# A change to a kernel

A Trainium2 kernel in raw Bass. Each change is traced through the code before it is run; then its result is given, and at the end why.

## The inputs

From the reference program:

~~~python
kernel_name = 'mk_adj_preln_d1_adj_1024_094b8a'
_drawn_inputs = setup_inputs
def setup_inputs(seed: int = 0):
    np.random.seed(seed)
    _w = jnp.asarray
    def _rec_inputs():
        import jax
        import jax.numpy as jnp
        _gk = jax.random.key(seed)
        x = -0.0002928 + 1 * jax.random.normal(jax.random.fold_in(_gk, 1), (4096, 1024), jnp.float32)
        _a = jax.random.bernoulli(jax.random.fold_in(_gk, 2), 0.00390625, (4096, 4096))
        _a = jnp.logical_or(_a, jnp.swapaxes(_a, -1, -2))
        _a = jnp.logical_or(_a, jnp.eye(4096, dtype=bool))
        _af = _a.astype(jnp.float32)
        adj = _af
        return x, adj
    x, adj = _rec_inputs()
    def _L0_gnn_setup():
        import jax, jax.numpy as jnp
        import numpy as np
        N = 4096
        D_IN = 1024
        H = 16
        DH = D_IN // H
        ALPHA = 0.2
        MASK_VAL = -65500.0
        key = jax.random.key(seed)
        ks = jax.random.split(key, 7)
        x = jax.random.normal(ks[0], (N, D_IN), dtype=jnp.float32)
        adj = jax.random.randint(ks[1], (N, N), 0, 2).astype(jnp.float32)
        s = 1.0 / np.sqrt(D_IN)
        W_seq = jax.random.normal(ks[2], (D_IN, D_IN), dtype=jnp.float32) * s
        a1 = jax.random.normal(ks[3], (DH,), dtype=jnp.float32) / np.sqrt(DH)
        a2 = jax.random.normal(ks[4], (DH,), dtype=jnp.float32) / np.sqrt(DH)
        W_out = jax.random.normal(ks[5], (D_IN, D_IN), dtype=jnp.float32) * s
        b_out = jax.random.normal(ks[6], (D_IN,), dtype=jnp.float32) * 0.01
        return {'x': x, 'adj': adj, 'W_seq': W_seq, 'a1': a1, 'a2': a2, 'W_out': W_out, 'b_out': b_out}
    _L0_gnn_all = _L0_gnn_setup()
    _L0_gnn_in = {k: v for k, v in _L0_gnn_all.items() if k in ('W_seq', 'a1', 'a2', 'W_out', 'b_out', )}
    del _L0_gnn_all
    return {
        "x": x,
        "adj": adj,
        "L0_gnn_W_seq": _L0_gnn_in["W_seq"],
        "L0_gnn_a1": _L0_gnn_in["a1"],
        "L0_gnn_a2": _L0_gnn_in["a2"],
        "L0_gnn_W_out": _L0_gnn_in["W_out"],
        "L0_gnn_b_out": _L0_gnn_in["b_out"],
    }
def setup_inputs(seed=0):
    import zlib
    import numpy as np
    out = dict(_drawn_inputs(seed))
    spreads = {}
    factors = {'L0_gnn_a1': 3.409, 'L0_gnn_b_out': 6.555}
    for name, (base, spread) in spreads.items():
        noise = np.random.default_rng([zlib.crc32(name.encode()), seed]).standard_normal(out[name].shape)
        drawn = base * np.exp(spread * noise) if base else spread * noise
        out[name] = jnp.asarray(drawn.astype(out[name].dtype))
    for name, factor in factors.items():
        out[name] = (out[name] * factor).astype(out[name].dtype)
    return out
~~~

## The kernel

This version passes the check below. Parts that the changes do not touch are left out, as marked.

~~~python
from contextlib import ExitStack
import concourse.bass as bass
from concourse import mybir
F32 = mybir.dt.float32
F16 = mybir.dt.float16
BF16 = mybir.dt.bfloat16
F8 = mybir.dt.float8e4
U8 = mybir.dt.uint8
I8 = mybir.dt.int8
U32 = mybir.dt.uint32
ALU = mybir.AluOpType
ACT = mybir.ActivationFunctionType
AX_X = mybir.AxisListType.X
RMAX = bass.bass_isa.ReduceOp.max
P = 128
# ... lines 16 to 20 left out
X_SCALE = 64.0
W_SCALE = 1024.0
E_SCALE = 64.0
def build(nc, x, adj, w_seq, a1, a2, w_out, b_out, out):
    N, D = x.shape
    DH = a1.shape[0]
    H = D // DH
    T = N // P
    K = D // P
    BANK = 512
    NY = D // BANK
    Q = 4
    QJ = T // Q
    IG = 8
    GI = IG * P
    NG = T // IG
    J = 4
    C = T // J
    M1_SLOTS, M0_SLOTS = 4, 2
    DC = DH + 1
    NV = 4 * DC
# ... lines 42 to 44 left out
    assert T % IG == 0 and QT * NG == T and NV <= BANK
    seq_d = nc.dram_tensor("seq_by_head", (H, P, T, DH), F32, kind="Internal").ap()
    pack_d = nc.dram_tensor("pack_by_head", (H, P, PK), F32, kind="Internal").ap()
    arow_d = nc.dram_tensor("a_by_head", (H, N), F32, kind="Internal").ap()
    hid_d = nc.dram_tensor("hidden", (N, D), F32, kind="Internal").ap()
    def tools(ctx):
# ... lines 51 to 59 stand in the diff
                    sp.wait_ge(lo_made, k - slots + 1)
                sp.dma_start(stage[:, s, :], dram[k * P:(k + 1) * P, :]).then_inc(loaded[s], 16)
            if act:
                act.wait_ge(loaded[s], 16 * (k // slots + 1))
                act.activation(whi[:, k, :], stage[:, s, :], ACT.Copy, scale=W_SCALE).then_inc(hi_made, 1)
            if dve:
                dve.wait_ge(hi_made, k + 1)
                dve.scalar_tensor_tensor(wlo[:, k, :], stage[:, s, :], W_SCALE, whi[:, k, :], ALU.mult,
                                         ALU.subtract).then_inc(lo_made, 1)
# ... lines 69 to 73 left out
    def identity(pool, tile, zeroed, made):
        pool.memset(tile[:], 0.0).then_inc(zeroed, 1)
        pool.wait_ge(zeroed, 1)
        pool.affine_select(out=tile[:], in_=tile[:], compare_op=ALU.not_equal, fill=1.0, base=0,
                           pattern=[[-1, P]], channel_multiplier=1).then_inc(made, 1)
    def project(adjT, A, B):
        with ExitStack() as ctx:
            sb, ps, sem = tools(ctx)
            whi = sb("w_seq_hi", [P, K, D], F16)
            wlo = sb("w_seq_lo", [P, K, D], F16)
            x_in = sb("x_in", [P, D], F32)
            xn = sb("xn", [P, D], F32)
            hT = sb("hT", [P, 2, 2, K, P], F16)
# ... lines 87 to 89 left out
            ident = sb("ident", [P, P], F32)
# ... lines 91 to 98 left out
            y_ps = ps("y_ps", [P, 2, D], F32)
            adj_ps = ps("adj_ps", [P, 2, QJ, P], BF16)
            w_loaded = [sem(f"w_loaded{n}") for n in range(Q)]
            whi_made, wlo_made = sem("whi_made"), sem("wlo_made")
            hi_made = sem("hT_hi_made")
            a12_loaded = sem("a12_loaded")
            x_loaded = sem("x_loaded")
# ... lines 106 to 108 left out
            zeroed, zeroed16 = sem("zeroed"), sem("zeroed16")
            ident_made = sem("ident_made")
# ... lines 111 to 118 left out
            hT_made = sem("hT_made")
            y_done = sem("y_done")
            seq_made = sem("seq_made")
            seq_stored = sem("seq_stored")
            prod_made = sem("prod_made")
            score_made = sem("score_made")
            block = ctx.enter_context(nc.Block())
            @block.sync
            def _(sp):
                sp.dma_start(x_in[:], x[0:P, :]).then_inc(x_loaded, 16)
# ... lines 129 to 142 left out
            def _(pool):
                identity(pool, ident, zeroed, ident_made)
                identity(pool, ident16, zeroed16, ident_made)
            @block.vector
            def _(dve):
# ... lines 148 to 168 left out
                def take_lo(t, s):
                    for n in range(2):
                        ks = slice(n * K // 2, (n + 1) * K // 2)
                        dve.wait_ge(hi_made, 2 * t + n + 1)
                        dve.scalar_tensor_tensor(hT[:, s, 1, ks, :], xT_ps[:, ks, :], 0.0, hT[:, s, 0, ks, :],
                                                 ALU.max, ALU.subtract).then_inc(hT_made, 1)
# ... lines 175 to 198 left out
            def _(act):
# ... lines 200 to 202 left out
                def take_h(t, s):
                    act.wait_ge(y_done, t + 1)
                    for n in range(2):
                        act.wait_ge(xT_done, 2 * t + n + 2)
                        act.activation(hT[:, s, 0, n * K // 2:(n + 1) * K // 2, :],
                                       xT_ps[:, n * K // 2:(n + 1) * K // 2, :], ACT.Relu
                                       ).then_inc(hi_made, 1)
# ... lines 210 to 231 left out
            def _(pe):
# ... lines 233 to 251 left out
                with pe.Fori(0, T // 2) as tp:
                    for s in range(2):
# ... lines 254 to 265 left out
                        i.then_inc(y_done, 1)
    def factors(A, B):
        with ExitStack() as ctx:
            sb, ps, sem = tools(ctx)
            ident = sb("ident_f", [P, P], F32)
# ... lines 271 to 280 left out
            zeroed, ident_made = sem("zeroed_f"), sem("ident_made_f")
# ... lines 282 to 286 left out
            block = ctx.enter_context(nc.Block())
            @block.gpsimd
            def _(pool):
                identity(pool, ident, zeroed, ident_made)
                pool.wait_ge(top_made, 1)
                pool.partition_all_reduce(bmax[:], top[:], P, RMAX).then_inc(bmax_made, 1)
            @block.vector
            def _(dve):
# ... lines 295 to 297 left out
                dve.tensor_scalar(pack[:, :, 0:T], heads_first(B), -1.0, None, ALU.mult).then_inc(pack_made, 1)
                dve.wait_ge(bmax_made, 1)
                wide = bmax[:].unsqueeze(2).to_broadcast([P, H, T])
                dve.tensor_tensor(diff[:], heads_first(B), wide, ALU.subtract).then_inc(args_made, 1)
                dve.tensor_tensor(z[:], heads_first(A), wide, ALU.add).then_inc(args_made, 1)
                dve.wait_ge(args_made, 2)
                dve.tensor_scalar(zlo[:], z[:], 0.0, 1.0 - ALPHA, ALU.min, ALU.mult).then_inc(args_made, 1)
                dve.tensor_scalar(zhi[:], z[:], 0.0, ALPHA - 1.0, ALU.max, ALU.mult).then_inc(args_made, 1)
                dve.wait_ge(e_made, 2)
                for n in range(2):
                    dve.tensor_scalar(pack[:, :, (n + 1) * T:(n + 2) * T], e[:, n, :, :], E_SCALE * LO_SCALE,
                                      None, ALU.mult).then_inc(pack_made, 1)
            @block.tensor
            def _(pe):
                pe.wait_ge(ident_made, 1)
                for g in range(T // 4):
                    if g >= 2:
                        pe.wait_ge(aT_taken, g - 1)
                    for n in range(4):
                        i = pe.transpose(aT_ps[0:H, g % 2, n * P:(n + 1) * P], A[:, 4 * g + n, :], ident[:])
                    i.then_inc(aT_done, 1)
            @block.scalar
            def _(act):
                for g in range(T // 4):
                    act.wait_ge(aT_done, g + 1)
                    act.activation(aT[:, g * BANK:(g + 1) * BANK], aT_ps[0:H, g % 2, :], ACT.Copy
                                   ).then_inc(aT_taken, 1)
                act.wait_ge(args_made, 4)
                act.activation(e[:, 0], diff[:], ACT.Exp).then_inc(e_made, 1)
                act.activation(e[:, 1], diff[:], ACT.Exp, scale=ALPHA).then_inc(e_made, 1)
                F = pack[:, :, 3 * T:5 * T].rearrange("p h (t two) -> p h t two", two=2)
                act.activation(F[:, :, :, 0], zlo[:], ACT.Exp).then_inc(pack_made, 1)
                act.activation(F[:, :, :, 1], zhi[:], ACT.Exp).then_inc(pack_made, 1)
            @block.sync
            def _(sp):
                sp.wait_ge(aT_taken, T // 4)
                sp.dma_start(arow_d, aT[:]).then_inc(stored, 16)
# ... lines 335 to 347 stand in the diff
            lo_part = sb("lo_part", [P, 2, 2, 2, DC], F32)
            side = sb("side", [P, IG, 2, DC], F32)
# ... lines 350 to 355 stand in the diff
            ones_made = sem("ones_made")
            prod_made = sem("prod_v_made")
            hi_made = sem("hi_made")
            vals_made = sem("vals_made")
            above_act = sem("above_act")
            above_dve = sem("above_dve")
            m1_made = sem("m1_made")
            m0_made = sem("m0_made")
            masks_used = sem("masks_used")
            waits_passed = sem("waits_passed")
            acc_done = sem("acc_done")
            lo_taken = sem("lo_taken")
            acc_free = sem("acc_free")
            sides_scaled = sem("sides_scaled")
            both_made = sem("both_made")
# ... lines 371 to 381 stand in the diff
                def load_pack(h, slot):
                    sp.dma_start(pack[:, slot, :], pack_d[bass.ds(h, 1), :, :].rearrange("h p c -> (h p) c")
                                 ).then_inc(pack_loaded[slot], 16)
                def load_arow(h, g, slot):
                    sp.dma_start(arow[:, slot, :], arow_d[bass.ds(h, 1), g * GI:(g + 1) * GI]
                                 .rearrange("h n -> (h n)").partition_broadcast(P)).then_inc(arow_loaded[slot], 16)
                sp.sem_inc(hid_stored, 16)
                load_pack(0, 0)
                load_arow(0, 0, 0)
                for q in range(NG):
                    if q:
                        sp.wait_ge(prod_made, 2 * q)
# ... lines 394 to 419 stand in the diff
                    hs, gs = (s + (g // NG)) % 2, g % NG
                    grp = (2 * hp + s) * NG + g
                    n = grp * C + c
                    act.wait_ge(masks_used, n + 1)
                    if c == 0:
                        act.wait_ge(arow_loaded[gs % 2], 16 * ((2 * hp + s) * (NG // 2) + g // 2 + 1))
                    for j in range(J - ON_DVE[c]):
                        i = act.activation(m1[:, c % M1_SLOTS, j, :].bitcast(I8), arow[:, gs % 2, :], ACT.Sign,
                                           bias=pack[:, hs, c * J + j:c * J + j + 1], scale=-1.0)
                    i.then_inc(above_act, 1)
                def hi(q, slot, qq, e):
# ... lines 431 to 436 stand in the diff
                    for e in range(2):
# ... lines 438 to 456 stand in the diff
                                    act.wait_ge(acc_done, 3 * n + p + 1)
                                else:
                                    act.wait_ge(masks_used, M1_SLOTS + C * (n + 1))
                                act.wait_ge(acc_free, 4 * n + p + 3)
# ... lines 461 to 469 stand in the diff
                    dve.wait_ge(masks_used, n + 1)
                    dve.wait_ge(arow_loaded[gs % 2], 16 * ((2 * hp + s) * (NG // 2) + g // 2 + 1))
                    for j in range(J - ON_DVE[c], J):
                        i = dve.tensor_scalar(m1[:, c % M1_SLOTS, j, :].bitcast(U8), arow[:, gs % 2, :],
                                              pack[:, hs, c * J + j:c * J + j + 1], 255.0, ALU.is_gt, ALU.mult)
# ... lines 475 to 481 stand in the diff
                    m = m1[:, c % M1_SLOTS].bitcast(U32)
                    dve.scalar_tensor_tensor(m, m, TOP_BITS, adj_bits(g, c), ALU.bitwise_xor, ALU.bitwise_and
# ... lines 484 to 490 stand in the diff
                    dve.wait_ge(masks_used, n + 1 + M1_SLOTS - M0_SLOTS)
                    dve.tensor_scalar(m0[:, c % M0_SLOTS].bitcast(U32), m1[:, c % M1_SLOTS].bitcast(U32),
                                      TOP_BITS, 1, ALU.bitwise_and, ALU.logical_shift_right).then_inc(m0_made, 1)
                def prepare(q, slot, qq, e):
                    E = pack[:, slot, (e + 1) * T + qq * QT:(e + 1) * T + (qq + 1) * QT]
                    dve.wait_ge(seq_loaded, 16 * (q + 1))
                    if not isinstance(q, int) or q:
                        dve.wait_ge(vals_made, 2 * q + e - 1)
                    dve.tensor_tensor(prod[:, e], seq1[:], E.unsqueeze(2).to_broadcast([P, QT, DC]), ALU.mult
                                      ).then_inc(prod_made, 1)
                def lo(q, slot, qq, e):
                    v = vals[:, slot, qq * QT:(qq + 1) * QT, e]
                    dve.wait_ge(prod_made, 2 * q + e + 1)
                    dve.wait_ge(hi_made, 2 * q + e + 1)
                    dve.scalar_tensor_tensor(v[:, :, 1, :], v[:, :, 0, :], -LO_SCALE, prod[:, e], ALU.mult, ALU.add
                                             ).then_inc(vals_made, 1)
                def take(n, p):
                    acc4 = acc[:, 2 * p:2 * p + 2, 0:NV].rearrange("p b (m x d) -> p b m x d", m=2, x=2)
                    dve.wait_ge(lo_taken, 4 * n + p + 1)
                    dve.tensor_tensor(side[:, 2 * p:2 * p + 2], lo_part[:, p % 2], acc4[:, :, :, 0, :], ALU.add
                                      ).then_inc(acc_free, 1)
# ... lines 512 to 517 stand in the diff
                for q in range(NG):
                    for e in range(2):
                        prepare(q, 0, q, e)
                    for e in range(2):
                        lo(q, 0, q, e)
                compare(0, 0, 0, 0)
# ... lines 524 to 533 stand in the diff
                                    take(n, p)
                            def scale():
                                F = pack[:, s, 3 * T + 2 * IG * g:3 * T + 2 * IG * (g + 1)]
                                side_m = side[:].rearrange("p b m d -> p (b m) d")
                                dve.wait_ge(acc_free, 4 * n + 8)
                                dve.tensor_tensor(side_m, side_m, F.unsqueeze(2).to_broadcast([P, 2 * IG, DC]),
                                                  ALU.mult).then_inc(sides_scaled, 1)
                            def add():
                                dve.wait_ge(sides_scaled, n + 2)
                                dve.tensor_tensor(both, side[:, :, 0, :], side[:, :, 1, :], ALU.add
                                                  ).then_inc(both_made, 1)
                            def invert():
                                dve.wait_ge(both_made, n + 1)
                                dve.reciprocal(rden[:], both[:, :, DH:DC]).then_inc(rden_made, 1)
                            def divide():
# ... lines 549 to 562 stand in the diff
                            mask0(hp, s, g + 1, 1)
                            scale()
                            mask1(hp, s, g + 1, 2, add)
                            mask0(hp, s, g + 1, 2)
# ... lines 567 to 575 stand in the diff
                            n = (2 * hp + s) * NG + g
                            pe.wait_ge(vals_made, 2 * NG * (2 * hp + s + 1))
                            for c in range(C):
                                pe.wait_ge(m0_made, C * n + c + 1)
                                pe.sem_inc(waits_passed, 1)
                                for t in range(IG):
                                    if c == 0 and t % 2 == 0:
                                        pe.wait_ge(acc_free, 4 * n + t // 2 + 1)
                                        pe.sem_inc(waits_passed, 1)
                                    for j in range(J):
                                        v = vals[:, s, c * J + j].rearrange("p m x d -> p m (x d)")
                                        first, last = c == 0 and j == 0, c == C - 1 and j == J - 1
                                        for m, mask in enumerate((m1, m0)):
                                            slot = c % (M0_SLOTS if m else M1_SLOTS)
                                            i = pe.matmul(acc[:, t, m * 2 * DC:(m + 1) * 2 * DC],
                                                          mask[:, slot, j, t * P:(t + 1) * P], v[:, m, :],
                                                          start=first and m == 0, stop=last and m == 1,
                                                          skip_group_check=True)
# ... lines 594 to 664 stand in the diff
                        pe.wait_ge(y_taken, t + 1)
                        for k in range(K):
                            if k % (K // 2) == 0:
                                pe.wait_ge(hT_made, 2 * t + 2 * k // K + 3)
                            if k == K // 2:
                                turn(t + 1, 1 - s)
                            pe.wait_ge(wlo_made, k + 1)
# ... lines 672 to 732 stand in the diff
            A = inner.enter_context(nc.sbuf_tensor("A", [P, T, H], F32))
# ... lines 734 to 741 stand in the diff
    import concourse.bacc as _bacc
    from concourse import mybir as _mybir
    from concourse.bass_utils import run_bass_kernel_spmd as _run
    nc = _bacc.Bacc("TRN2", target_bir_lowering=False, num_devices=1)
# ... lines 746 to 754 left out
~~~

## The check

Each version is built for the chip and then run in the instruction-level simulator with its race detector on. The run must end, and the outputs must be finite and agree with the reference within bounds. A version can fail by a data race, a semaphore race, a deadlock, NaN or inf, wrong values, a read of memory that it has not written, or a refusal by the build. The simulator fills memory that was never written with NaN and refuses most reads of bytes that still belong to an earlier tile.

## Change 1, to the kernel above

~~~diff
--- before.py
+++ after.py
@@ -51,9 +51,9 @@
         return (lambda name, shape, dt: ctx.enter_context(nc.sbuf_tensor(name, shape, dt)),
                 lambda name, shape, dt: ctx.enter_context(nc.psum_tensor(name, shape, dt)),
                 lambda name: ctx.enter_context(nc.semaphore(name)))
-    def split_weights(sp, act, dve, dram, stage, whi, wlo, loaded, hi_made, lo_made):
+    def split_weights(sp, act, dve, dram, stage, whi, wlo, loaded, hi_made, lo_made, k0=0, k1=K):
         slots = stage.shape[1]
-        for k in range(K):
+        for k in range(k0, k1):
             s = k % slots
             if sp:
                 if k >= slots:
@@ -335,13 +335,14 @@
                 sp.wait_ge(pack_made, 5)
                 sp.dma_start(pack_d.rearrange("h p c -> p h c"), pack[:]).then_inc(stored, 16)
                 sp.wait_ge(stored, 32)
-    def attend(adjT):
+    def attend_and_output(adjT):
         with ExitStack() as ctx:
             sb, ps, sem = tools(ctx)
             arow = sb("arow", [P, 2, GI], F32)
             m1 = sb("m1", [P, M1_SLOTS, J, GI], F8)
             m0 = sb("m0", [P, M0_SLOTS, J, GI], F8)
-            vals = sb("vals", [P, 2, T, 2, 2, DC], F16)
+            vals_flat = sb("vals", [P, 2, T * NV], F16)
+            vals = vals_flat[:].rearrange("p s (t m x d) -> p s t m x d", t=T, m=2, x=2)
             pack = sb("pack_h", [P, 2, PK], F32)
             seq1 = sb("seq1", [P, QT, DC], F32)
             prod = sb("prod_v", [P, 2, QT, DC], F32)
@@ -350,6 +351,25 @@
             both, hid = side[:, :, 0, :], side[:, :, 1, 0:DH]
             rden = sb("rden", [P, IG, 1], F32)
             acc = ps("acc", [P, IG, BANK], F32)
+            ADJ_LOW_READ = 1 + C * (NG * H - 1) + C // 2
+            def row(t, rows, dt):
+                return adjT[:, t:t + rows, :].rearrange("p t n -> p (t n)").bitcast(dt)
+            assert N == 4 * D and K == 8
+            whi = row(0, 4, F16).rearrange("p (k d) -> p k d", k=K)
+            wlo = row(4, 4, F16).rearrange("p (k d) -> p k d", k=K)
+            h_in = row(8, 2, F32).rearrange("p (s d) -> p s d", s=2)
+            x_in = row(10, 2, F32).rearrange("p (s d) -> p s d", s=2)
+            hT = row(12, 2, F16).rearrange("p (s x k n) -> p s x k n", s=2, x=2, k=K)
+            bias = row(14, 1, F32)
+            y = row(16, 1, F32)
+            low = row(17, 1, F32)
+            ex = row(18, 2, F32).rearrange("p (s d) -> p s d", s=2)
+            high = row(20, 1, F32)
+            res = row(21, 2, F32).rearrange("p (s d) -> p s d", s=2)
+            ident = row(23, 1, F32)[:, 0:P]
+            stage = vals_flat[:, 0, 0:8 * D].bitcast(F32).rearrange("p (s d) -> p s d", s=4)
+            hT_ps = acc[:, 0:2, :].rearrange("p b (k n) -> p (b k) n", n=P)
+            y_ps = acc[:, 2:6, :].rearrange("p (s b) c -> p s (b c)", s=2)
             pack_loaded = [sem(f"pack_loaded{n}") for n in range(2)]
             seq_loaded = sem("seq_loaded")
             arow_loaded = [sem(f"arow_loaded{n}") for n in range(2)]
@@ -371,11 +391,28 @@
             rden_made = sem("rden_made")
             hid_made = sem("hid_made")
             hid_stored = sem("hid_stored")
+            w_loaded = [sem(f"w_out_loaded{n}") for n in range(4)]
+            whi_made, wlo_made = sem("w_out_hi_made"), sem("w_out_lo_made")
+            hT_hi_made = sem("hT_hi_made_o")
+            bias_loaded = sem("bias_loaded")
+            h_loaded = [sem(f"h_loaded{n}") for n in range(2)]
+            x_loaded = [sem(f"x_loaded_o{n}") for n in range(2)]
+            zeroed, ident_made = sem("zeroed_o"), sem("ident_made_o")
+            turned = sem("turned")
+            hT_made = sem("hT_made_o")
+            y_done = sem("y_done_o")
+            y_taken = sem("y_taken")
+            low_made, ex_made, high_made = sem("low_made"), sem("ex_made"), sem("high_made")
+            res_made = sem("res_made")
+            out_stored = [sem(f"out_stored{n}") for n in range(2)]
             block = ctx.enter_context(nc.Block())
-            def head(hp, s, ahead):
-                return (2 * hp + s + ahead) % H
             @block.sync
             def _(sp):
+                def load_weights(k0, k1):
+                    split_weights(sp, None, None, w_out, stage, whi, wlo, w_loaded, whi_made, wlo_made, k0, k1)
+                def load_h(t, s):
+                    sp.wait_ge(turned, 2 * t + 2)
+                    sp.dma_start(h_in[:, s, :], hid_d[bass.ts(t % T, P), :]).then_inc(h_loaded[s], 16)
                 def load_seq(h, q):
                     sp.dma_start(seq1[:, :, 0:DH], seq_d[bass.ds(h, 1), :, q * QT:(q + 1) * QT, :]
                                  .rearrange("h p t d -> (h p) t d")).then_inc(seq_loaded, 16)
@@ -394,26 +431,48 @@
                     load_seq(0, q)
                 sp.wait_ge(prod_made, 2 * NG)
                 load_seq(1, 0)
-                with sp.Fori(0, H // 2) as hp:
+                def pair(hp, last):
                     for s in range(2):
                         for g in range(NG):
-                            n = (2 * hp + s) * NG + g
-                            if g == 0:
+                            h = 2 * hp + s
+                            n = h * NG + g
+                            if g == 0 and not (last and s):
                                 sp.wait_ge(sides_scaled, n + 1)
-                                load_pack(head(hp, s, 1), 1 - s)
-                            sp.wait_ge(m1_made, C * n + 1)
-                            load_arow(head(hp, s, (g + 1) // NG), (g + 1) % NG, (g + 1) % 2)
-                            sp.wait_ge(prod_made, 2 * (n + NG + 1))
-                            load_seq(head(hp, s, 1 + (g + 1) // NG), (g + 1) % NG)
+                                load_pack(h + 1, 1 - s)
+                            if not (last and s and g == NG - 1):
+                                sp.wait_ge(m1_made, C * n + 1)
+                                load_arow(h + (g + 1) // NG, (g + 1) % NG, (g + 1) % 2)
+                            if not (last and (s or g == NG - 1)):
+                                sp.wait_ge(prod_made, 2 * (n + NG + 1))
+                                load_seq(h + 1 + (g + 1) // NG, (g + 1) % NG)
+                            if last and s and g == 0:
+                                sp.wait_ge(masks_used, M1_SLOTS + C * NG * (H - 1))
+                                load_weights(0, 4)
+                            if last and s and g == NG - 1:
+                                sp.wait_ge(m1_made, ADJ_LOW_READ)
+                                load_weights(4, K)
+                                sp.wait_ge(hid_stored, 16 * (n - NG + 2))
+                                load_h(0, 0)
+                                load_h(1, 1)
+                                sp.dma_start(bias[:], b_out.partition_broadcast(P)).then_inc(bias_loaded, 16)
                             sp.wait_ge(hid_made, n + 2)
                             sp.dma_start(hid_d[g * GI:(g + 1) * GI, :]
                                          .rearrange("(t p) c -> p t c", p=P)[:, :, bass.ts(2 * hp + s, DH)],
                                          hid).then_inc(hid_stored, 16)
+                with sp.Fori(0, H // 2 - 1) as hp:
+                    pair(hp, False)
+                pair(H // 2 - 1, True)
                 sp.wait_ge(hid_stored, 16 * (H * NG + 1))
-                sp.wait_ge(seq_loaded, 16 * (H * NG + NG + 1))
-                for slot in range(2):
-                    sp.wait_ge(pack_loaded[slot], 16 * (H // 2 + 1 - slot))
-                    sp.wait_ge(arow_loaded[slot], 16 * (H * NG // 2 + 1 - slot))
+                with sp.Fori(0, T // 2) as tp:
+                    for s in range(2):
+                        t = 2 * tp + s
+                        load_h(t + 2, s)
+                        sp.wait_ge(res_made, t + 1)
+                        sp.dma_start(x_in[:, s, :], x[bass.ts(t, P), :]).then_inc(x_loaded[s], 16)
+            @block.gpsimd
+            def _(pool):
+                pool.wait_ge(m1_made, 1 + C * NG * H)
+                identity(pool, ident, zeroed, ident_made)
             @block.scalar
             def _(act):
                 def compare(hp, s, g, c):
@@ -431,6 +490,8 @@
                     act.wait_ge(prod_made, 2 * q + e + 1)
                     act.activation(vals[:, slot, qq * QT:(qq + 1) * QT, e, 0, :], prod[:, e, :, :], ACT.Copy,
                                    scale=1.0 / LO_SCALE).then_inc(hi_made, 1)
+                def split(k0, k1):
+                    split_weights(None, act, None, w_out, stage, whi, wlo, w_loaded, whi_made, wlo_made, k0, k1)
                 act.wait_ge(pack_loaded[0], 16)
                 act.sem_inc(acc_free, 4)
                 for q in range(NG):
@@ -438,19 +499,26 @@
                         hi(q, 0, q, e)
                 for c in range(C // 2):
                     compare(0, 0, 0, c)
-                with act.Fori(0, H // 2) as hp:
+                def pair(hp, last):
                     for s in range(2):
                         for g in range(NG):
                             n = (2 * hp + s) * NG + g
+                            ending = last and s and g == NG - 1
                             for c in range(C // 2, C):
                                 compare(hp, s, g, c)
-                                if c in (C // 2 + 1, C // 2 + 2):
+                                if ending:
+                                    if c == C // 2:
+                                        act.wait_ge(m1_made, ADJ_LOW_READ)
+                                    split(c - C // 2, c - C // 2 + 1)
+                                if c in (C // 2 + 1, C // 2 + 2) and not (last and s):
                                     if g == 0 and c == C // 2 + 1:
                                         act.wait_ge(masks_used, M1_SLOTS + C * n)
                                     hi(n + NG, 1 - s, g, c - C // 2 - 1)
-                            if g == NG - 1:
+                            if ending:
+                                split(C // 2, K)
+                            elif g == NG - 1:
                                 act.wait_ge(pack_loaded[1 - s], 16 * (hp + 1 + s))
-                            for c in range(C // 2 - 1):
+                            for c in range(0 if ending else C // 2 - 1):
                                 compare(hp, s, g + 1, c)
                             for p in range(IG // 2):
                                 if p < IG // 2 - 1:
@@ -461,9 +529,41 @@
                                 acc4 = acc[:, 2 * p:2 * p + 2, 0:NV].rearrange("p b (m x d) -> p b m x d", m=2, x=2)
                                 act.activation(lo_part[:, p % 2], acc4[:, :, :, 1, :], ACT.Copy,
                                                scale=1.0 / LO_SCALE).then_inc(lo_taken, 1)
-                            compare(hp, s, g + 1, C // 2 - 1)
+                            if not ending:
+                                compare(hp, s, g + 1, C // 2 - 1)
+                with act.Fori(0, H // 2 - 1) as hp:
+                    pair(hp, False)
+                pair(H // 2 - 1, True)
+                def take_h(t, s):
+                    act.wait_ge(y_done, t + 1)
+                    for n in range(2):
+                        act.wait_ge(turned, 2 * t + n + 5)
+                        act.activation(hT[:, s, 0, n * K // 2:(n + 1) * K // 2, :],
+                                       hT_ps[:, n * K // 2:(n + 1) * K // 2, :], ACT.Copy, scale=X_SCALE
+                                       ).then_inc(hT_hi_made, 1)
+                for n in range(2):
+                    act.sem_inc(out_stored[n], 16)
+                take_h(0, 0)
+                with act.Fori(0, T // 2) as tp:
+                    for s in range(2):
+                        t = 2 * tp + s
+                        take_h(t + 1, 1 - s)
+                        act.wait_ge(low_made, t + 1)
+                        act.activation(ex[:, s, :], low[:], ACT.Exp).then_inc(ex_made, 1)
+                        act.wait_ge(res_made, t + 3)
+                        act.dma_start(out[bass.ts(t, P), :], res[:, s, :]).then_inc(out_stored[s], 16)
+                for n in range(2):
+                    act.wait_ge(out_stored[n], 16 * (T // 2 + 1))
             @block.vector
             def _(dve):
+                def split(k0, k1):
+                    split_weights(None, None, dve, w_out, stage, whi, wlo, w_loaded, whi_made, wlo_made, k0, k1)
+                def take_lo(t, s):
+                    for n in range(2):
+                        ks = slice(n * K // 2, (n + 1) * K // 2)
+                        dve.wait_ge(hT_hi_made, 2 * t + n + 1)
+                        dve.scalar_tensor_tensor(hT[:, s, 1, ks, :], hT_ps[:, ks, :], X_SCALE, hT[:, s, 0, ks, :],
+                                                 ALU.mult, ALU.subtract).then_inc(hT_made, 1)
                 def compare(hp, s, g, c):
                     hs, gs = (s + (g // NG)) % 2, g % NG
                     n = ((2 * hp + s) * NG + g) * C + c
@@ -475,7 +575,7 @@
                     i.then_inc(above_dve, 1)
                 def adj_bits(g, c):
                     return adjT[:, c * J:(c + 1) * J, (g % NG) * GI:(g % NG + 1) * GI].bitcast(U32)
-                def mask1(hp, s, g, c, between=None):
+                def mask1(hp, s, g, c, between=None, final=False):
                     n = ((2 * hp + s) * NG + g) * C + c
                     dve.wait_ge(above_dve, n + 1)
                     dve.wait_ge(above_act, n + 1)
@@ -484,7 +584,8 @@
                                              ).then_inc(m1_made, 1)
                     if between:
                         between()
-                    compare(hp, s, g + (c + 1) // C, (c + 1) % C)
+                    if not final:
+                        compare(hp, s, g + (c + 1) // C, (c + 1) % C)
                 def mask0(hp, s, g, c):
                     n = ((2 * hp + s) * NG + g) * C + c
                     dve.wait_ge(m1_made, n + 2)
@@ -512,6 +613,9 @@
                 dve.sem_inc(m1_made, 1)
                 dve.sem_inc(sides_scaled, 1)
                 dve.sem_inc(hid_made, 1)
+                dve.sem_inc(hT_made, 2)
+                dve.sem_inc(y_taken, 2)
+                dve.sem_inc(res_made, 2)
                 dve.memset(seq1[:, :, DH:DC], 1.0).then_inc(ones_made, 1)
                 dve.wait_ge(ones_made, 1)
                 dve.wait_ge(pack_loaded[0], 16)
@@ -524,10 +628,11 @@
                 for c in range(C // 2):
                     mask1(0, 0, 0, c)
                     mask0(0, 0, 0, c)
-                with dve.Fori(0, H // 2) as hp:
+                def pair(hp, last):
                     for s in range(2):
                         for g in range(NG):
                             n = (2 * hp + s) * NG + g
+                            ending = last and s and g == NG - 1
                             def take_all():
                                 dve.wait_ge(hid_stored, 16 * (n + 1))
                                 for p in range(IG // 2):
@@ -549,14 +654,28 @@
                                 dve.wait_ge(rden_made, n + 1)
                                 dve.tensor_tensor(hid, both[:, :, 0:DH], rden[:].to_broadcast([P, IG, DH]),
                                                   ALU.mult).then_inc(hid_made, 1)
-                            if g == 0:
+                            if g == 0 and not (last and s):
                                 dve.wait_ge(pack_loaded[1 - s], 16 * (hp + 1 + s))
                             q = n + NG
                             ahead = (lambda: prepare(q, 1 - s, g, 0), lambda: prepare(q, 1 - s, g, 1),
                                      lambda: lo(q, 1 - s, g, 0), lambda: lo(q, 1 - s, g, 1))
+                            if last and s:
+                                ahead = [None] * 4
+                            if ending:
+                                ahead = [lambda k=k: split(k, k + 1) for k in range(4)]
+                                dve.wait_ge(m1_made, ADJ_LOW_READ)
                             for k in range(C // 2):
-                                mask1(hp, s, g, C // 2 + k, ahead[k])
+                                mask1(hp, s, g, C // 2 + k, ahead[k], ending and k == C // 2 - 1)
                                 mask0(hp, s, g, C // 2 + k)
+                            if ending:
+                                split(4, K)
+                                take_all()
+                                take_lo(0, 0)
+                                scale()
+                                add()
+                                invert()
+                                divide()
+                                continue
                             mask1(hp, s, g + 1, 0)
                             mask0(hp, s, g + 1, 0)
                             mask1(hp, s, g + 1, 1, take_all)
@@ -567,9 +686,41 @@
                             invert()
                             mask1(hp, s, g + 1, 3, divide)
                             mask0(hp, s, g + 1, 3)
+                with dve.Fori(0, H // 2 - 1) as hp:
+                    pair(hp, False)
+                pair(H // 2 - 1, True)
+                dve.wait_ge(m1_made, 1 + C * NG * H)
+                dve.wait_ge(bias_loaded, 16)
+                with dve.Fori(0, T // 2) as tp:
+                    for s in range(2):
+                        t = 2 * tp + s
+                        take_lo(t + 1, 1 - s)
+                        dve.wait_ge(y_done, t + 3)
+                        dve.scalar_tensor_tensor(y[:], y_ps[:, s, :], 1.0 / (X_SCALE * W_SCALE), bias[:],
+                                                 ALU.mult, ALU.add).then_inc(y_taken, 1)
+                        dve.wait_ge(y_taken, t + 3)
+                        dve.tensor_scalar(low[:], y[:], 0.0, None, ALU.min).then_inc(low_made, 1)
+                        dve.wait_ge(x_loaded[s], 16 * (tp + 1))
+                        dve.wait_ge(res_made, t + 2)
+                        dve.scalar_tensor_tensor(high[:], y[:], 0.0, x_in[:, s, :], ALU.max, ALU.add
+                                                 ).then_inc(high_made, 1)
+                        dve.wait_ge(ex_made, t + 1)
+                        dve.wait_ge(high_made, t + 1)
+                        dve.wait_ge(out_stored[s], 16 * (tp + 1))
+                        dve.scalar_tensor_tensor(res[:, s, :], ex[:, s, :], -1.0, high[:], ALU.add, ALU.add
+                                                 ).then_inc(res_made, 1)
             @block.tensor
             def _(pe):
+                def turn(t, s):
+                    pe.wait_ge(h_loaded[s], 16 * (t // 2 + 1))
+                    pe.wait_ge(hT_made, 2 * t + 2)
+                    for k in range(K):
+                        i = pe.transpose(hT_ps[:, k, :], h_in[:, s, k * P:(k + 1) * P], ident[:])
+                        if k % (K // 2) == K // 2 - 1:
+                            i.then_inc(turned, 1)
                 pe.sem_inc(masks_used, M1_SLOTS)
+                pe.sem_inc(turned, 4)
+                pe.sem_inc(y_done, 2)
                 with pe.Fori(0, H // 2) as hp:
                     for s in range(2):
                         with pe.Fori(0, NG) as g:
@@ -594,71 +745,10 @@
                                     if c == C - 1 and t % 2 == 1 and t < IG - 1:
                                         i.then_inc(acc_done, 1)
                                 i.then_inc(masks_used, 1)
-                pe.wait_ge(masks_used, M1_SLOTS + C * NG * H)
-                pe.sem_inc(masks_used, C // 2)
-    def output():
-        with ExitStack() as ctx:
-            sb, ps, sem = tools(ctx)
-            whi = sb("w_out_hi", [P, K, D], F16)
-            wlo = sb("w_out_lo", [P, K, D], F16)
-            stage = sb("w_out_stage", [P, 4, D], F32)
-            h_in = sb("h_in", [P, 2, D], F32)
-            x_in = sb("x_in_o", [P, 2, D], F32)
-            bias = sb("bias", [P, D], F32)
-            ident = sb("ident_o", [P, P], F32)
-            hT = sb("hT_o", [P, 2, 2, K, P], F16)
-            y = sb("y", [P, D], F32)
-            low = sb("low", [P, D], F32)
-            ex = sb("ex", [P, 2, D], F32)
-            high = sb("high", [P, D], F32)
-            res = sb("res", [P, 2, D], F32)
-            hT_ps = ps("hT_ps", [P, K, P], F32)
-            y_ps = ps("y_ps_o", [P, 2, D], F32)
-            w_loaded = [sem(f"w_out_loaded{n}") for n in range(4)]
-            whi_made, wlo_made = sem("w_out_hi_made"), sem("w_out_lo_made")
-            hi_made = sem("hT_hi_made_o")
-            bias_loaded = sem("bias_loaded")
-            h_loaded = [sem(f"h_loaded{n}") for n in range(2)]
-            x_loaded = [sem(f"x_loaded_o{n}") for n in range(2)]
-            zeroed, ident_made = sem("zeroed_o"), sem("ident_made_o")
-            turned = sem("turned")
-            hT_made = sem("hT_made_o")
-            y_done = sem("y_done_o")
-            y_taken = sem("y_taken")
-            low_made, ex_made, high_made = sem("low_made"), sem("ex_made"), sem("high_made")
-            res_made = sem("res_made")
-            out_stored = [sem(f"out_stored{n}") for n in range(2)]
-            block = ctx.enter_context(nc.Block())
-            @block.sync
-            def _(sp):
-                def load_h(t, s):
-                    sp.wait_ge(turned, 2 * t + 2)
-                    sp.dma_start(h_in[:, s, :], hid_d[bass.ts(t % T, P), :]).then_inc(h_loaded[s], 16)
-                load_h(0, 0)
-                split_weights(sp, None, None, w_out, stage, whi, wlo, w_loaded, whi_made, wlo_made)
-                sp.dma_start(bias[:], b_out.partition_broadcast(P)).then_inc(bias_loaded, 16)
-                with sp.Fori(0, T // 2) as tp:
-                    for s in range(2):
-                        t = 2 * tp + s
-                        load_h(t + 1, 1 - s)
-                        sp.wait_ge(res_made, t + 1)
-                        sp.dma_start(x_in[:, s, :], x[bass.ts(t, P), :]).then_inc(x_loaded[s], 16)
-            @block.gpsimd
-            def _(pool):
-                identity(pool, ident, zeroed, ident_made)
-            @block.tensor
-            def _(pe):
-                def turn(t, s):
-                    pe.wait_ge(h_loaded[s], 16 * (t // 2 + 1))
-                    pe.wait_ge(hT_made, 2 * t + 2)
-                    for k in range(K):
-                        i = pe.transpose(hT_ps[:, k, :], h_in[:, s, k * P:(k + 1) * P], ident[:])
-                        if k % (K // 2) == K // 2 - 1:
-                            i.then_inc(turned, 1)
-                pe.sem_inc(turned, 4)
-                pe.sem_inc(y_done, 2)
                 pe.wait_ge(ident_made, 1)
+                pe.wait_ge(acc_free, 4 * NG * H + 1)
                 turn(0, 0)
+                pe.wait_ge(acc_free, 4 * NG * H + 3)
                 with pe.Fori(0, T // 2) as tp:
                     for s in range(2):
                         t = 2 * tp + s
@@ -672,61 +762,6 @@
                             for n in range(NY):
                                 i = multiply(pe, y_ps[:, s], hT[:, s], whi, wlo, k, n)
                         i.then_inc(y_done, 1)
-            @block.scalar
-            def _(act):
-                def take_h(t, s):
-                    act.wait_ge(y_done, t + 1)
-                    for n in range(2):
-                        act.wait_ge(turned, 2 * t + n + 5)
-                        act.activation(hT[:, s, 0, n * K // 2:(n + 1) * K // 2, :],
-                                       hT_ps[:, n * K // 2:(n + 1) * K // 2, :], ACT.Copy, scale=X_SCALE
-                                       ).then_inc(hi_made, 1)
-                for n in range(2):
-                    act.sem_inc(out_stored[n], 16)
-                split_weights(None, act, None, w_out, stage, whi, wlo, w_loaded, whi_made, wlo_made)
-                take_h(0, 0)
-                with act.Fori(0, T // 2) as tp:
-                    for s in range(2):
-                        t = 2 * tp + s
-                        take_h(t + 1, 1 - s)
-                        act.wait_ge(low_made, t + 1)
-                        act.activation(ex[:, s, :], low[:], ACT.Exp).then_inc(ex_made, 1)
-                        act.wait_ge(res_made, t + 3)
-                        act.dma_start(out[bass.ts(t, P), :], res[:, s, :]).then_inc(out_stored[s], 16)
-                for n in range(2):
-                    act.wait_ge(out_stored[n], 16 * (T // 2 + 1))
-            @block.vector
-            def _(dve):
-                def take_lo(t, s):
-                    for n in range(2):
-                        ks = slice(n * K // 2, (n + 1) * K // 2)
-                        dve.wait_ge(hi_made, 2 * t + n + 1)
-                        dve.scalar_tensor_tensor(hT[:, s, 1, ks, :], hT_ps[:, ks, :], X_SCALE, hT[:, s, 0, ks, :],
-                                                 ALU.mult, ALU.subtract).then_inc(hT_made, 1)
-                dve.sem_inc(hT_made, 2)
-                dve.sem_inc(y_taken, 2)
-                dve.sem_inc(res_made, 2)
-                split_weights(None, None, dve, w_out, stage, whi, wlo, w_loaded, whi_made, wlo_made)
-                take_lo(0, 0)
-                dve.wait_ge(bias_loaded, 16)
-                with dve.Fori(0, T // 2) as tp:
-                    for s in range(2):
-                        t = 2 * tp + s
-                        take_lo(t + 1, 1 - s)
-                        dve.wait_ge(y_done, t + 3)
-                        dve.scalar_tensor_tensor(y[:], y_ps[:, s, :], 1.0 / (X_SCALE * W_SCALE), bias[:],
-                                                 ALU.mult, ALU.add).then_inc(y_taken, 1)
-                        dve.wait_ge(y_taken, t + 3)
-                        dve.tensor_scalar(low[:], y[:], 0.0, None, ALU.min).then_inc(low_made, 1)
-                        dve.wait_ge(x_loaded[s], 16 * (tp + 1))
-                        dve.wait_ge(res_made, t + 2)
-                        dve.scalar_tensor_tensor(high[:], y[:], 0.0, x_in[:, s, :], ALU.max, ALU.add
-                                                 ).then_inc(high_made, 1)
-                        dve.wait_ge(ex_made, t + 1)
-                        dve.wait_ge(high_made, t + 1)
-                        dve.wait_ge(out_stored[s], 16 * (tp + 1))
-                        dve.scalar_tensor_tensor(res[:, s, :], ex[:, s, :], -1.0, high[:], ALU.add, ALU.add
-                                                 ).then_inc(res_made, 1)
     with ExitStack() as ctx:
         adjT = ctx.enter_context(nc.sbuf_tensor("adjT", [P, T, N], U8))
         with ExitStack() as inner:
@@ -734,8 +769,7 @@
             B = inner.enter_context(nc.sbuf_tensor("B", [P, T, H], F32))
             project(adjT, A, B)
             factors(A, B)
-        attend(adjT)
-    output()
+        attend_and_output(adjT)
 _INS = ["x", "adj", "L0_gnn_W_seq", "L0_gnn_a1", "L0_gnn_a2", "L0_gnn_W_out", "L0_gnn_b_out"]
 def kernel(**inputs):
     import numpy as _np
~~~

### Trace

1. Hunks in order.
- `split_weights` gains a `k0, k1` range.
- `attend` becomes `attend_and_output`; `vals` becomes a view of `vals_flat`.
- Output buffers become bitcast views of `adjT` rows, of `vals_flat[:, 0]` (`stage`) and of `acc` (`hT_ps`, `y_ps`); the output semaphores move in.
- SP: `pair(hp, last)` for seven looped pairs and one peeled pair. The wrap-around prefetches and their closing waits go; weight, h and bias loads come in.
- Pool: identity after `m1_made`. ACT and DVE: peeled last pair, splits interleaved, output tail. PE: `acc_free` waits before `turn(0, 0)` and before the output loop.
- The old `output()` goes.

2. Constants: T=32, K=8, H=16, NG=4, C=8, J=4, DC=65, NV=260. An `adjT` row is 4096 bytes per partition.
- `whi`, `wlo`: 8·1024·2 = 16384 bytes, four rows each (0–3, 4–7).
- `h_in` 8–9, `x_in` 10–11. `hT`: 2·2·8·128·2 = 8192 bytes, rows 12–13. `bias` 14.
- `y` 16, `low` 17, `ex` 18–19, `high` 20, `res` 21–22, `ident` 23.
- Nothing overlaps. `stage` is 8192 F16 of the 8320 in slot 0, which is 4 slots of 1024 F32. `vals_flat` has the byte size of the old `vals`, so attention's SBUF allocation is unchanged.

3. Are rows 0–15 dead when overwritten? `adj_bits(g, c)` reads rows 4c..4c+3, so c=0..3 covers 0–15. `m1_made` starts at 1. Before group 63's own iteration DVE has issued 4 + 63·8 = 508 `mask1`, which gives 509. `ADJ_LOW_READ` = 1 + 8·63 + 4 = 509. SP waits for it before `load_weights(4, K)`, `load_h` and the bias; ACT waits before `split(0, 1)`; DVE waits itself. The count is exact.

4. Rows 16–23 belong to c=4, 5. Pool writes `ident` after `m1_made` 1 + 512 = 513. The calls total 4 + 63·8 + 4 = 512, so 513 is reached. DVE waits for 513 before `y`, `low`, `high` and `res`; ACT writes `ex` only after `low_made`, which follows. No adjacency read is left.

5. `stage` over `vals` slot 0. Slot 0 serves even heads, last head 14. The first loads wait for `masks_used` 4 + 8·4·15 = 484, the end of head 14's last matmul. Could ACT or DVE refill slot 0 during head 15? `hi` has `not (last and s)` and `ahead = [None] * 4`, so neither does. PE needs `vals_made` 128 for head 15: 8 at the start and 8 in each of heads 0–14 make 128.

6. Trailing prefetches.
- `load_pack` at h=14 brings head 15.
- `load_arow` at n=62 brings the last group (slot 1: 32 loads; ACT waits for 16·(30+1+1)).
- `load_seq(15, 0)` comes from h=13, g=3, and (15, 1..3) from h=14, g=0..2.
All are consumed, so the removed SP waits have nothing left to cover.

7. `load_h(0, 0)` reads rows 0–127 in all columns, including head 15's, stored as group 60. The wait is `16 * (n - NG + 2)` = 16·61. With the initial 16 that proves 60 stores, groups 0–59 only. Is group 60 unordered? SP's preceding iteration waited for `hid_made` 64, the divide of group 62. That divide follows `take_all` of group 62 on DVE, which waited for `hid_stored` 16·63, meaning groups 0–61. Group 62's store was issued only after `hid_made` 64, so its increments could not help meet that count. The number is one short in itself, but the order holds through DVE. `load_h(1, 1)` also lies in group 0's rows.

8. Liveness of the last group.
- ACT `compare(4)` needs `masks_used` 509, chunk c=0 done, whose masks exist already. Then `split(0, 1)` needs `w_loaded[0]`, issued at g=0.
- DVE `mask1(4)`, then `split(0)` on `whi_made` 1, then `mask0(4)`. ACT `compare(7)` needs chunk 3, whose masks precede this iteration, so the chain advances.
- SP's k=4..7 loads wait for `wlo_made` 1..4, produced in those four trips. ACT and DVE finish 4..7 before `lo_part` and `take_all`.
- DVE's `take_lo(0, 0)` needs PE's turn: `ident_made` (513 passed), `acc_free` from `take_all`, and `h_loaded[0]`, issued before SP blocks on `hid_made` 65. No cycle.
- The final `mask1` has `final` true and skips its compare. DVE's `continue` skips its masks and compares for a group 64, as ACT skips its compares, so the removed `masks_used` increment is not needed; the last real wait is 4 + 512 = 516, the total available.

9. PSUM reuse. `hT_ps` is banks 0–1. `acc_free` starts at 4, and `take(63, 0)` makes 4 + 252 + 1 = 257 = 4·64 + 1, as PE waits. `y_ps` is banks 2–5, released by takes 1 and 2, count 259 = 4·64 + 3. ACT's reads precede each take through `lo_taken`. Each half turn fills one bank, and `turned` 5 releases bank 0 while PE writes bank 1. PE's next turn waits for both `take_lo` halves. Per the Trainium skill's page on PSUM, different banks may be accessed at once.

10. Output tail. `load_h(t + 2, s)` waits for `turned` 2t+6: t=0 needs 6, which is `turn(0)` complete. A middle trip, t=16, needs 38 = 4 + 2·17, `turn(16)` complete. `turn(t+1)` needs load t+1, issued earlier, so there is no cycle. `x_in[s]` at t=2 waits for `res_made` 3, after `high(0)` has read it. The y, low, ex and res chain keeps its old waits.

11. Last trip: `load_h(33, 1)` waits for 68 = 4 + 2·32 and rereads `hid_d` rows 128–255. PE turns only up to t=32, so nobody waits for this load. Its destination's last reader, `turn(31)`, is behind the wait, and nothing reads or reuses `h_in` slot 1 afterwards. Its increment has no later wait in the block. Whether leaving the semaphore's scope adds a clear is not shown, and the old `output()` consumed every load. An open risk, with no failing line.

12. View legality. Every offset is a multiple of its dtype; `acc[:, 0:2, :]` merges strides 512 and 128·4, and `y_ps` merges two contiguous banks. Operand engines and dtypes match the old separate tensors. `multiply`'s body is left out; it receives the same shapes.

13. Weighing. No failing line was found. The riskiest new accesses are the early `load_h`, closed by DVE's `hid_stored` wait behind `hid_made` 64, and the overlay on live adjacency rows, closed by `ADJ_LOW_READ` and 513. The unawaited last load is the main doubt. The forecast is a pass.

Verdict before the run: it passes the check (chance of passing: 77 in 100).

### Result

The version passed the check.

## Why change 1 passed

A near version failed with a data race:

~~~text
PsumBankConflict: PSUM bank conflict (core 0): DVE READ(acc) and the earlier PE WRITE(acc) both use PSUM bank 0, partitions 0-31, and nothing orders them: the earlier instruction is PE instruction #35628 and engine DVE is only synchronized with PE instructions through #35624.
Prior Instruction I-5945 :  PE Matmult out=[dt.float32@acc_set+384:[[4096, 128], [1, 128]]] in=[dt.float32@adjT_set+23552:[[32768, 128], [1, 128]], dt.float32@adjT_set+8576:[[32768, 128], [1, 128]]] start_tensor_calc=True stop_tensor_calc=True is_transpose=True tile_size=(128, 128) tile_position=(0, 0)  update:S[turned]++1
[cut]
~~~

From that version to this one:

~~~diff
--- before.py
+++ after.py
@@ -394,5 +394,5 @@
             w_loaded = [sem(f"w_out_loaded{n}") for n in range(4)]
             whi_made, wlo_made = sem("w_out_hi_made"), sem("w_out_lo_made")
-            hi_made = sem("hT_hi_made_o")
+            hT_hi_made = sem("hT_hi_made_o")
             bias_loaded = sem("bias_loaded")
             h_loaded = [sem(f"h_loaded{n}") for n in range(2)]
@@ -541,5 +541,5 @@
                         act.activation(hT[:, s, 0, n * K // 2:(n + 1) * K // 2, :],
                                        hT_ps[:, n * K // 2:(n + 1) * K // 2, :], ACT.Copy, scale=X_SCALE
-                                       ).then_inc(hi_made, 1)
+                                       ).then_inc(hT_hi_made, 1)
                 for n in range(2):
                     act.sem_inc(out_stored[n], 16)
@@ -562,5 +562,5 @@
                     for n in range(2):
                         ks = slice(n * K // 2, (n + 1) * K // 2)
-                        dve.wait_ge(hi_made, 2 * t + n + 1)
+                        dve.wait_ge(hT_hi_made, 2 * t + n + 1)
                         dve.scalar_tensor_tensor(hT[:, s, 1, ks, :], hT_ps[:, ks, :], X_SCALE, hT[:, s, 0, ks, :],
                                                  ALU.mult, ALU.subtract).then_inc(hT_made, 1)
~~~

The merge puts two ACT-to-DVE counters in one Python function. Attention has `hi_made = sem("hi_made")`, and the output stage needs its own. This version binds the second as `hT_hi_made`, and `take_lo` waits on `dve.wait_ge(hT_hi_made, 2 * t + n + 1)`. Only `take_h` increments that counter, and `take_h` itself waits for `turned`, so DVE reads `hT_ps` after PE's transposes.

The near version rebinds `hi_made` to `sem("hT_hi_made_o")`. The nested attention functions look the name up when called, so `hi` and `lo` use that semaphore too. Attention raises it 2 · 4 · 16 = 128 times, while `take_lo` never needs more than 2 · 32 + 1 + 1 = 66. Every such wait passes at once.

The message fits. The transpose at `acc_set+384` is k = 3 in bank 0, reading `ident` (row 23: 23552 floats) and `h_in` slot 0 (8192 + 384 = 8576). The DVE read is likely `take_lo(0, 0)`; its instruction is cut.

The Python binding comes from the code. The conflict comes from the message. The Trainium skill's PSUM page says TensorE writing and VectorE reading one bank and quadrant together collide, so ordering is required.

The trace in hindsight. Step 9 came nearest: it places `hT_ps` in banks 0–1 and releases bank 0 by `turned` 5. Yet it relies on `take_lo` running after `take_h` without quoting the `hT_hi_made` wait or comparing that name with attention's `hi_made`. Step 13 therefore names other risks.

Recounted and sound: 509, 513, 484, 257, 259, 516, and step 7's order, where 16·61 covers only groups 0–59 and DVE's 16·63 covers groups 0–61.

The pass settles step 11's doubt about the unawaited `load_h(33, 1)` for this check, not for a chip (not run there). Step 12 rested on the left-out body of `multiply`.

To carry over. When two kernel stages are merged into one Python function, check each semaphore name for a second binding: nested functions use the last one, and a wait then passes on counts left by the earlier stage.
